# A change to a kernel

A Trainium2 kernel in raw Bass. Each change is traced through the code before it is run; then its result is given, and at the end why.

## The inputs

From the reference program:

~~~python
kernel_name = 'mk_cond_seq_d2_seqx_r4_622d43'
~~~

The reference program's inputs, by name, type and shape:

~~~text
x: float32 [8, 256, 512]
itok_B_17_1546: int32 [8]
itok_B_1_2: int32 [8]
_lenS: int32 [8]
L0_cond_Wq: float32 [512, 512]
L0_cond_Wk: float32 [512, 512]
L0_cond_Wv: float32 [512, 512]
L0_cond_Wp: float32 [512, 512]
L0_cond_bp: float32 [512]
L0_cond_cW1: float32 [512, 2048]
L0_cond_cb1: float32 [2048]
L0_cond_cW2: float32 [2048, 512]
L0_cond_cb2: float32 [512]
L0_cond_mW1: float32 [1024, 2048]
L0_cond_mb1: float32 [2048]
L0_cond_mW2: float32 [2048, 512]
L0_cond_mb2: float32 [512]
L1_cond_W_down: float32 [3, 512, 256]
L1_cond_b_down: float32 [3, 256]
L1_cond_W_up: float32 [3, 256, 512]
L1_cond_b_up: float32 [3, 512]
L1_cond_ln_w: float32 [3, 512]
L1_cond_ln_b: float32 [3, 512]
~~~

## The kernel

This version passes the check below. Parts that the changes do not touch are left out, as marked.

~~~python
from contextlib import ExitStack
import concourse.bass as bass
from concourse import mybir
F32 = mybir.dt.float32
F32R = mybir.dt.float32r
I32 = mybir.dt.int32
ACT = mybir.ActivationFunctionType
ALU = mybir.AluOpType
AX_X = mybir.AxisListType.X
P = 128
LN_EPS = 1e-5
KB = 1024
def build(nc, x, codes, experts, Wq, Wk, Wv, Wp, bp, cW1, cb1, cW2, cb2, mW1, mb1, mW2, mb2,
          W_down, b_down, W_up, b_up, ln_w, ln_b, out):
    B, T, V = x.shape
    H = cW1.shape[1]
    E, _, BN = W_down.shape
    SEQ = 2
    TB = SEQ * T
    NB = B // SEQ
    NBAT = NB // 2
    KT = V // P
    TT = TB // P
# ... lines 24 to 26 left out
    NQ = H // (2 * P)
# ... lines 28 to 30 left out
    x_rows = x.rearrange("b t v -> (b t) v")
# ... lines 32 to 43 left out
    proj_hi = nc.dram_tensor("proj_hi", (P, 2, KT * V), F32, kind="Internal").ap()
    proj_lo = nc.dram_tensor("proj_lo", (P, 2, KT * V), F32, kind="Internal").ap()
    pre_d = nc.dram_tensor("pre_d", (NQ - 3, P, 4 * TB), F32, kind="Internal").ap()
    xt_d = nc.dram_tensor("xt_d", (2, P, KT * TB), F32, kind="Internal").ap()
    BIAS = ((bp, V), (cb1, H), (cb2, V), (mb1, H), (mb2, V))
# ... lines 49 to 54 left out
    with ExitStack() as ctx:
        sb = lambda name, shape, dt=F32: ctx.enter_context(nc.sbuf_tensor(name, shape, dt))
        sem = lambda name: ctx.enter_context(nc.semaphore(name))
        arena = sb("arena", [P, 220 * 256])
        base = nc.sbuf_base - 220 * KB
        at = lambda name, off, shape, dt=F32: nc.alloc_sbuf_tensor_at(name, shape, dt, offset=base + off)
        X0, Y0, W1H, W1R, W2R, SB0, ACC0, R0, S0 = (k * KB for k in (0, 56, 112, 144, 152, 160, 184, 200, 216))
        ident = sb("ident", [P, P])
# ... lines 63 to 88 left out
        ta_hi = at("ta_hi", X0, [P, 7, 2, TB], F32R)
        ta_lo = at("ta_lo", X0 + 28 * KB, [P, 7, 2, TB], F32R)
        tc_hi = at("tc_hi", Y0, [P, 7, 2, TB], F32R)
        tc_lo = at("tc_lo", Y0 + 28 * KB, [P, 7, 2, TB], F32R)
        hid_hi = [at(f"hid_hi{i}", o, [P, 2, 2, 2, TB], F32R) for i, o in enumerate((Y0, X0))]
        hid_lo = [at(f"hid_lo{i}", o + 16 * KB, [P, 2, 2, 2, TB], F32R) for i, o in enumerate((Y0, X0))]
        w2_hi = [at(f"w2_hi{i}", o + 32 * KB, [P, 2, 2, V], F32R) for i, o in enumerate((Y0, X0))]
        w2_lo = [at(f"w2_lo{i}", o + 40 * KB, [P, 2, 2, V], F32R) for i, o in enumerate((Y0, X0))]
        w1_hi = [at(f"w1_hi{i}", W1H + o * KB, [P, 7, 2, P], F32R) for i, o in enumerate((18, 0))]
        w1_lo = [at(f"w1_lo{i}", W1H + (o + 7) * KB, [P, 7, 2, P], F32R) for i, o in enumerate((18, 0))]
        s_f = at("s_f", S0, [P, 4, 2, P])
        s_g = at("s_g", X0 + 52 * KB, [P, 4, 2, P])
        w1_raw = at("w1_raw", W1R, [P, 2, KT, 2 * P])
        w2_raw = at("w2_raw", W2R, [P, 2, 2, V])
# ... lines 103 to 109 stand in the diff
        y_lo = [at(f"y_lo{i}", o, [P, KT, TB], F32R) for i, o in enumerate((X0 + 40 * KB, Y0 + 40 * KB))]
        probs = at("probs", X0 + 48 * KB, [P, 2, TT, T])
        aw_hi = [at(f"aw_hi{i}", Y0 + o * KB, [P, KT * V], F32R) for i, o in enumerate((0, 16))]
        aw_lo = [at(f"aw_lo{i}", Y0 + o * KB, [P, KT * V], F32R) for i, o in enumerate((8, 24))]
        pT_hi = [at(f"pT_hi{i}", o, [P, SEQ, TS * T], F32R) for i, o in enumerate((Y0 + 48 * KB, SB0))]
        pT_lo = [at(f"pT_lo{i}", o, [P, SEQ, TS * T], F32R) for i, o in enumerate((Y0 + 52 * KB, SB0 + 4 * KB))]
# ... lines 116 to 122 stand in the diff
        wk_raw = at("wk_raw", Y0 + 32 * KB, [P, KT, V])
        wv_raw = at("wv_raw", ACC0, [P, KT, V])
        wp_raw = at("wp_raw", ACC0 + 8 * KB, [P, KT, V])
        wt_hi = [at(f"wt_hi{i}", X0 + 16 * i * KB, [P, KT, V], F32R) for i in range(3)]
        wt_lo = [at(f"wt_lo{i}", X0 + (16 * i + 8) * KB, [P, KT, V], F32R) for i in range(3)]
        wp_hi = at("wp_hi", SB0, [P, KT, V], F32R)
        wp_lo = at("wp_lo", SB0 + 8 * KB, [P, KT, V], F32R)
        bias_rows = at("bias_rows", SB0 + 16 * KB, [P, P])
        e_raw = [at(f"e_raw{k}", o, [P, 2, EW]) for k, o in enumerate((W1R, W2R, X0 + 48 * KB))]
        pair = lambda name, off, shape, size: (at(name + "h", off, shape, F32R), at(name + "l", off + size * KB, shape, F32R))
        e_at = {o: pair(f"e{k}", o, [P, SEQ, EW], 8) for k, o in enumerate((SB0, R0, Y0, Y0 + 16 * KB))}
        e_dn = [e_at[o] for o in (SB0, SB0, R0, SB0)]
        e_up = [e_at[o] for o in (R0, R0, Y0, Y0 + 16 * KB)]
        xp = [pair(f"xp{k}", o, [P, KT, TB], 8) for k, o in enumerate((W1H, Y0, Y0 + 32 * KB, W1H))]
        h3 = [pair(f"h3{k}", o, [P, MT, TB], 4) for k, o in enumerate((X0 + 48 * KB, X0 + 32 * KB, W1H + 16 * KB,
                                                                      SB0 + 16 * KB))]
        gel = [at(f"gel{k}", o, [P, MT, TB]) for k, o in enumerate((S0, X0 + 40 * KB, W1H + 24 * KB, S0))]
        ln_p = [at(f"ln_p{k}", o, [P, SEQ, 2, V]) for k, o in enumerate((W2R, Y0, Y0 + 48 * KB, X0))]
        z_last = at("z_last", R0, [P, SEQ, TT, V])
        def z_tile(n, t):
            if n >= 2 * NBAT - 2:
                return z_last[:, n % 2, t, :]
            return acc[:, t, n % 2 * TB:(n % 2 + 1) * TB]
        ps = [ctx.enter_context(nc.psum_tensor(f"bank{i}", [P, 512], F32)) for i in range(8)]
# ... lines 147 to 153 stand in the diff
        w2_in = [sem(f"w2_in{s}") for s in range(2)]
        e_in = [[sem(f"e_in{t}_{s}") for s in range(2)] for t in range(3)]
        pre_in = [sem(f"pre_in{s}") for s in range(3)]
        pre_out = [sem(f"pre_out{s}") for s in range(3)]
        ln_in = [sem(f"ln_in{s}") for s in range(2)]
        stored = [sem(f"stored{s}") for s in range(2)]
# ... lines 160 to 166 stand in the diff
            sem(n) for n in ("wtr_hi", "wp_h", "fold_hi", "y_h", "v_h", "pT_h", "exp_done", "w1_h1",
                             "w1_h2", "w2_h", "e_h", "xp_h", "h3_h", "t_hi"))
        wtr_lo, wp_l, fold_lo, x_l, y_l, v_l, pT_l, w1_l1, w1_l2, w2_l, e_l, xp_l, h3_l, t_lo = (
            sem(n) for n in ("wtr_lo", "wp_l", "fold_lo", "x_l", "y_l", "v_l", "pT_l", "w1_l1", "w1_l2", "w2_l",
                             "e_l", "xp_l", "h3_l", "t_lo"))
        s1_done, s2_done, s5_done, c11_done, c12_done, c22_done, c21_done = (sem(n) for n in (
            "s1_done", "s2_done", "s5_done", "c11_done", "c12_done", "c22_done", "c21_done"))
        g_done = {k: sem(f"g{k}_done") for k in ("11", "12", "22", "21")}
        hid_h = {k: sem(f"hid_h{k}") for k in ("11", "12", "22", "21")}
        hid_l = {k: sem(f"hid_l{k}") for k in ("11", "12", "22", "21")}
        s_step, t_step, evac, resid_done, clip_done = (sem(n) for n in (
            "s_step", "t_step", "evac", "resid_done", "clip_done"))
        consts, iotas, ident_ready, bias_ready, ids_step, ids_ready, cb_step = (sem(n) for n in (
            "consts", "iotas", "ident_ready", "bias_ready", "ids_step", "ids_ready", "cb_step"))
        max_done, nmax_done, rinv_done, probs_done = (sem(n) for n in (
            "max_done", "nmax_done", "rinv_done", "probs_done"))
        sum_done, nmean_done, ssq_done = sem("sum_done"), sem("nmean_done"), sem("ssq_done")
        st_done, ag_done, ve_done, rstd_done, z_cent = (sem(n) for n in (
            "st_done", "ag_done", "ve_done", "rstd_done", "z_cent"))
        phase_of = lambda i: i // NQ
        chunk_of = lambda i: (i + NQ - 3) % NQ if i >= 2 * NQ else i % NQ
        quad = lambda b, i: QB * b + i
        has_l2 = lambda i: 0 <= i < QB and phase_of(i) != 1
        l2_of = lambda b, i: RB * b + (i if i < NQ else i - NQ)
        T_ORDER = ("B11", "B21", "T1", "B22", "T2", "T3", "T4")
# ... lines 192 to 198 stand in the diff
        TILE = {"11": (0, 0, 0), "12": (0, 1, 1), "22": (1, 1, 2), "21": (1, 0, 3)}
        def mm3(dst, w_h, w_l, a_h, a_l, start, stop, **kw):
            nc.tensor.matmul(dst, w_l, a_h, start=start, stop=False, **kw)
            nc.tensor.matmul(dst, w_h, a_h, start=False, stop=False, **kw)
            return nc.tensor.matmul(dst, w_h, a_l, start=False, stop=stop, **kw)
        raws = ((wq_raw, wq_in), (wk_raw, wk_in), (wv_raw, wv_in))
        T_SEQ = ((0, 0), (1, 0), (0, 1), (1, 1), (0, 2), (1, 2), (0, 3), (1, 3), (2, 0), (2, 1), (2, 2), (2, 3))
        def load_weight_tile(queue, i, d):
            dst, landed = raws[i]
            cols = slice(d * P, (d + 1) * P)
            queue.dma_start(dst[:, :, cols], square[i][:, :, cols]).then_inc(landed[d], 16)
        def pe_prologue(pe):
            pe.wait_ge(ident_ready, 1)
            for _ in range(8):
                nc.tensor.transpose(ps[7][:, 0:P], ident[:, :], ident[:, :])
            def weight_tile(c):
                i, d = T_SEQ[c]
                src, landed = raws[i]
# ... lines 217 to 219 left out
                for k in range(KT):
                    last = nc.tensor.transpose(ps[4 + c % 4][:, k * P:(k + 1) * P], src[:, k, d * P:(d + 1) * P],
                                               ident[:, :])
                last.then_inc(wtr_mm, 1)
            def fold_scores(d):
                pe.wait_ge(wtr_lo, 2 * d + 2)
                for m in range(KT):
                    last = mm3(ps[m][:, :], wt_hi[0][:, d, m * P:(m + 1) * P], wt_lo[0][:, d, m * P:(m + 1) * P],
                               wt_hi[1][:, d, :], wt_lo[1][:, d, :], d == 0, d == KT - 1)
                    if d == KT - 1:
                        last.then_inc(fold_mm, 1)
            def fold_values(m):
                for k in range(KT):
                    if m == 0:
                        pe.wait_ge(wtr_lo, 3 * KT)
                        pe.wait_ge(wp_l, k // 2 + 1)
                    last = mm3(ps[4 + m][:, :], wt_hi[2][:, k, m * P:(m + 1) * P], wt_lo[2][:, k, m * P:(m + 1) * P],
                               wp_hi[:, k, :], wp_lo[:, k, :], k == 0, k == KT - 1)
                last.then_inc(fold_mm, 1)
# ... lines 239 to 243 left out
            fold_scores(1)
            for c in range(8, 12):
                weight_tile(c)
            fold_scores(2)
# ... lines 248 to 273 stand in the diff
                pe.wait_ge(c21_done, QB - 1)
                pe.wait_ge(c11_done, QB - 1)
            elif n == 3:
                pe.wait_ge(c12_done, QB)
            steps = [(k, range(KT)) for k in range(KT)]
# ... lines 279 to 286 stand in the diff
                for j in tiles:
                    if k == 0 and n == 0:
                        pe.wait_ge(fold_lo, KT + j + 1)
                    elif k == 0 and n == 1:
# ... lines 291 to 295 left out
                    w = slice(k * V + j * P, k * V + (j + 1) * P)
                    last = mm3(ps[Y_BANK[n] + j][:, :], aw_hi[0][:, w], aw_lo[0][:, w], x_hi[:, i, k, :],
                               x_lo[:, i, k, :], k == 0, k == KT - 1)
                    if k == KT - 1:
                        last.then_inc(y_mm[j], 1)
        def pe_scores(pe, n):
# ... lines 302 to 310 stand in the diff
                    pe.wait_ge(y_l, 12 + (2, 3, 0, 1).index(t) + 1)
                elif t < 2:
                    pe.wait_ge(h3_l, 2 + t + 1)
                else:
                    pe.wait_ge(z_cent, t + 1)
                seq = slice(t // TS * T, (t // TS + 1) * T)
                for k in range(KT):
                    last = mm3(ps[S_BANK[n] + t][:, 0:T], y_hi[i][:, k, t * P:(t + 1) * P],
                               y_lo[i][:, k, t * P:(t + 1) * P], x_hi[:, i, k, seq], x_lo[:, i, k, seq],
                               k == 0, k == KT - 1)
                last.then_inc(s_mm, 1)
        def pe_values(pe, n):
            b, i = divmod(n, 2)
            if i == 0:
                if b:
                    pe.wait_ge(aw_in[1], 32)
                else:
                    pe.wait_ge(fold_lo, 2 * KT)
            for t in range(TT):
# ... lines 330 to 338 left out
                for k in range(KT):
                    last = mm3(ps[V_BANK[n] + t][:, :], x_hi[:, i, k, t * P:(t + 1) * P],
                               x_lo[:, i, k, t * P:(t + 1) * P], aw_hi[1][:, k * V:(k + 1) * V],
                               aw_lo[1][:, k * V:(k + 1) * V], k == 0, k == KT - 1)
                last.then_inc(v_mm, 1)
        def pe_probs_T(pe, n):
            i = n % 2
            for b in range(SEQ):
# ... lines 347 to 351 left out
                for u in range(TS):
                    for s in range(TS):
                        last = nc.tensor.transpose(ps[2 * i + b][:, u * T + s * P:u * T + (s + 1) * P],
                                                   probs[:, i, b * TS + s, u * P:(u + 1) * P], ident[:, :])
                last.then_inc(pT_mm, 1)
        def pe_attend(pe, n):
            i = n % 2
            bank0 = 0 if i else 4
            for b in range(SEQ):
                pe.wait_ge(pT_l, 2 * n + b + 1)
                for e in range(KT):
# ... lines 363 to 366 left out
                    for u in range(TS):
                        w = b * TS + u
                        last = mm3(ps[bank0 + e][:, b * T:(b + 1) * T], vv_hi[i][:, w, e * P:(e + 1) * P],
                                   vv_lo[i][:, w, e * P:(e + 1) * P], pT_hi[i][:, b, u * T:(u + 1) * T],
                                   pT_lo[i][:, b, u * T:(u + 1) * T], u == 0, u == TS - 1)
                    if b == SEQ - 1:
                        last.then_inc(pv_mm[e], 1)
# ... lines 374 to 391 left out
        def pe_down(pe, n, parts=(0, 1)):
# ... lines 393 to 396 left out
            for m, s in sorted(by_part, key=lambda a: a[1]) if n == 2 * NBAT - 1 else by_part:
# ... lines 398 to 407 left out
                for k in range(KT):
# ... lines 409 to 411 left out
                    last = mm3(ps[b0 + m][:, s * T:(s + 1) * T], d_hi[:, s, w], d_lo[:, s, w],
                               p_hi[:, k, s * T:(s + 1) * T], p_lo[:, k, s * T:(s + 1) * T],
                               k == 0, k == KT - 1)
                if s == SEQ - 1:
                    last.then_inc(down_mm, 1)
        def pe_up(pe, n):
# ... lines 418 to 437 left out
            def up_tile(t):
# ... lines 439 to 442 left out
                for m in range(MT):
                    w = slice(m * V, (m + 1) * V)
                    last = mm3(ps[b0 + t][:, :], t_hi3[:, m, tok], t_lo3[:, m, tok], u_hi[:, s, w],
                               u_lo[:, s, w], False, True, skip_group_check=True)
                last.then_inc(up_mm, 1)
# ... lines 448 to 452 left out
        def pe_mlp(pe, b):
            def l1(i, bank, w, t, start):
# ... lines 455 to 458 left out
                for k in range(2):
                    last = mm3(ps[BANKS[i % 2][bank]][:, :], w1_hi[i % 2][:, W_NO[w], k, :],
# ... lines 461 to 463 left out
            def first(i, which):
                g = quad(b, i)
                if which == 1:
# ... lines 467 to 469 left out
                    else:
                        pe.wait_ge(ao_done[0], 2 * b + 1 + i)
                    l1(i, 0, "A11", "B11", True).then_inc(p1_mm, 1)
                elif which == 2:
                    if i >= 2:
                        pe.wait_ge(c11_done, g - 1)
                    else:
                        pe.wait_ge(ao_done[1], 2 * b + 1 + i)
                    l1(i, 1, "A12", "B21", True).then_inc(p2_mm, 1)
                elif which == 5:
# ... lines 480 to 482 left out
                    else:
                        pe.wait_ge(ao_done[3 - i], 2 * b + 2)
# ... lines 485 to 502 left out
            def l2(i, k):
                r = l2_of(b, i)
                reg, slot = phase_of(i) // 2, r % 2
# ... lines 506 to 515 left out
                else:
                    pe.wait_ge(ao_done[2 + k], 2 * b + 1)
                for c in range(2):
                    w = slice(j * P, (j + 1) * P)
                    last = mm3(ps[6 + k % 2][:, :], w2_hi[reg][:, slot, c, w], w2_lo[reg][:, slot, c, w],
                               hid_hi[reg][:, slot, c, t, :], hid_lo[reg][:, slot, c, t, :], c == 0, c == 1)
                last.then_inc(l2_mm, 1)
# ... lines 523 to 547 left out
        def act_copy(dst, src):
            return nc.scalar.activation(dst, src, ACT.Copy)
# ... lines 550 to 552 left out
        def act_w1_first(act, b, i, part):
# ... lines 554 to 556 left out
            if part == 0:
# ... lines 558 to 560 left out
                elif i:
                    for e in range(KT):
                        act.wait_ge(pv_mm[e], 2 * b + 1)
                elif b:
                    act.wait_ge(p3_mm, QB * b)
                act_copy(w1_hi[i % 2][:, 0, :, :], a11).then_inc(w1_h1, 1)
                act_copy(w1_hi[i % 2][:, 1, :, :], a12).then_inc(w1_h1, 1)
            else:
                act.wait_ge(s_step, 4 * g + 3)
                act_copy(w1_hi[i % 2][:, 2:4, :, :], sf[:, 0:2, :, :]).then_inc(w1_h1, 1)
        def act_w1_second(act, b, i):
# ... lines 572 to 574 left out
            act_copy(w1_hi[i % 2][:, 4, :, :], raw_blocks(i)[3]).then_inc(w1_h2, 1)
            act.wait_ge(s_step, 4 * g + 4)
            act_copy(w1_hi[i % 2][:, 5:7, :, :], (s_g if i == 1 else s_f)[:, 2:4, :, :]).then_inc(w1_h2, 1)
        def act_w2(act, b, i):
# ... lines 579 to 584 left out
            act_copy(w2_hi[phase_of(i) // 2][:, r % 2, :, :], w2_raw[:, r % 2, :, :]).then_inc(w2_h, 1)
# ... lines 586 to 593 left out
        def act_s(act, b, i, which):
# ... lines 595 to 599 left out
            act_copy(sbc[:, i % 3, tile, :], ps[BANKS[i % 2][bank]][:, :]).then_inc(done, 1)
        def act_evac(act, b, k):
# ... lines 602 to 604 left out
            dst = acc[:, j, t * TB:(t + 1) * TB]
# ... lines 606 to 608 left out
            nc.scalar.activation(dst[:, 0:T], bank[:, 0:T], ACT.Identity, bias=cb_all[:, 2 * b + t, j, 0:1])
            nc.scalar.activation(dst[:, T:TB], bank[:, T:TB], ACT.Identity, bias=cb_all[:, 2 * b + t, j, 1:2])\
                .then_inc(evac, 1)
        def act_c21_copy(act, b, i):
            act_slot_free(act, b, i, "21")
            act.wait_ge(p4_mm, quad(b, i) + 1)
            act_copy(sbc[:, i % 3, 3, :], ps[BANKS[i % 2][0]][:, :]).then_inc(c21_done, 1)
        def act_gelu(act, b, i, key):
# ... lines 617 to 620 left out
            dst = sbc[:, i % 3, tile, :]
            if key == "21" and phase_of(i) == 0:
                act_slot_free(act, b, i, key)
                act.wait_ge(p4_mm, g + 1)
                last = nc.scalar.activation(dst, ps[BANKS[i % 2][0]][:, :], ACT.Gelu, **kw)
                last.then_inc(c21_done, 1)
# ... lines 627 to 629 left out
            nc.scalar.activation(dst, dst, ACT.Gelu, **kw).then_inc(g_done[key], 1)
        def act_hid(act, b, i, key):
# ... lines 632 to 642 left out
            else:
                act.wait_ge(proj_out, 64)
            act_copy(hid_hi[reg][:, r % 2, c, t, :], sbc[:, i % 3, tile, :]).then_inc(hid_h[key], 1)
# ... lines 646 to 648 left out
        def t_source(which, name):
# ... lines 650 to 652 left out
            return acc[:, 2 * (int(name[1]) - 1):2 * int(name[1]), tok * TB:(tok + 1) * TB]
# ... lines 654 to 657 left out
        def act_t(act, b, which, name):
# ... lines 659 to 663 left out
            else:
                for e in (0, 1) if name[1] == "1" else (2, 3):
                    act.wait_ge(ao_done[e], 2 * b + int(name[2]))
            act_copy(hi[:, T_NO[name], :, :], t_value(which, name)).then_inc(t_hi, 1)
        def act_x_hi(act, n):
            if n >= 2:
                act.wait_ge(xf_done, 4 * n + 4)
# ... lines 671 to 682 stand in the diff
                act_copy(dst(k), ps[bank0 + k][:, :]).then_inc(done, 1)
        def act_y(act, n):
            for j in (2, 3, 0, 1) if n == 3 else range(KT):
                act.wait_ge(y_mm[j], n + 1)
                act_copy(y_hi[n % 2][:, j, :], ps[Y_BANK[n] + j][:, :]).then_inc(y_h, 1)
        def act_exps(act, n):
            i = n % 2
            for t in range(TT):
                act.wait_ge(nmax_done, TT * n + t + 1)
                nc.scalar.activation(probs[:, i, t, :], ps[S_BANK[n] + t][:, 0:T], ACT.Exp, bias=nmx[:, t:t + 1], scale=SCALE,
                                     accum_out=rsum[:, t:t + 1]).then_inc(exp_done, 1)
        def act_probs_T(act, n):
            i = n % 2
            for b in range(SEQ):
                act.wait_ge(pT_mm, 2 * n + b + 1)
                act_copy(pT_hi[i][:, b, :], ps[2 * i + b][:, :]).then_inc(pT_h, 1)
        def act_ao(act, n):
# ... lines 700 to 702 left out
            for e in range(KT):
                act.wait_ge(pv_mm[e], n + 1)
                nc.scalar.activation(ao[:, n % 2, e, :], ps[(0 if n % 2 else 4) + e][:, :], ACT.Identity,
                                     bias=bias[:, BP + e:BP + e + 1]).then_inc(ao_done[e], 1)
        def act_expert_piece(act, bb, k):
# ... lines 708 to 710 left out
            if n == 0:
                if part:
                    act.wait_ge(x_l, 16)
                    act.wait_ge(xd_out, 32)
# ... lines 715 to 722 left out
            elif n == 2:
                if part:
                    act.wait_ge(p3_mm, QB * NBAT)
                else:
                    act.wait_ge(resid_done, 2 * NBAT)
# ... lines 728 to 732 left out
            dst = (e_up if part else e_dn)[n][0]
            act_copy(dst[:, s, :], e_raw[E_STAGE[bb][k]][:, s, :]).then_inc(e_h, 1)
        def act_xp(act, n):
            bb, pp = divmod(n, 2)
            for j in range(KT):
                act.wait_ge(clip_done, 4 * n + j + 1)
                if j == 0:
                    if n == 1:
                        for y in y_mm:
# ... lines 742 to 744 left out
                act_copy(xp[n][0][:, j, :], acc[:, j, pp * TB:(pp + 1) * TB]).then_inc(xp_h, 1)
        def act_up_bias(act, n):
            bb, pp = divmod(n, 2)
            for j in range(KT):
                act.wait_ge(xp_l, 4 * n + j + 1)
                for s in range(SEQ):
                    c0 = (2 * n + s) * KT + j
                    part = acc[:, j, pp * TB + s * T:pp * TB + (s + 1) * T]
                    last = nc.scalar.activation(part, part, ACT.Identity, bias=bu_all[:, c0:c0 + 1])
                last.then_inc(xb_done, 1)
        def act_down(act, n, parts=(0, 1)):
            bb, pp = divmod(n, 2)
            bank0 = (0, 4, 0, 2)[n]
            for m in parts:
# ... lines 759 to 769 left out
                for s in range(SEQ):
                    c0 = (2 * n + s) * MT + m
                    cols = slice(s * T, (s + 1) * T)
                    bank = ps[bank0 + m]
                    nc.scalar.activation(h3[n][0][:, m, cols], bank[:, cols], ACT.Gelu, bias=bd_all[:, c0:c0 + 1])
                    last = nc.scalar.activation(gel[n][:, m, cols], bank[:, cols], ACT.Gelu,
                                                bias=bd_all[:, c0:c0 + 1])
                last.then_inc(h3_h, 1)
# ... lines 778 to 842 left out
        def act_prologue(act):
            act.dma_start(exp_i[:, :], row_of(experts)).then_inc(experts_in, 16)
            for c, (i, d) in enumerate(T_SEQ):
                act.wait_ge(wtr_mm, c + 1)
                act_copy(wt_hi[i][:, d, :], ps[4 + c % 4][:, :]).then_inc(wtr_hi, 1)
                if c == 1:
                    for (src, n), off in zip(BIAS, offs):
                        act.dma_start(bias_rows[off:off + n // P, :], src.rearrange("(r p) -> r p", p=P)).then_inc(bias_in, 16)
# ... lines 851 to 859 stand in the diff
                                                 tiles)
            if b:
                act_x_hi(act, n)
                act_xp(act, n - 2)
                act_expert_piece(act, b - 1, 0)
                act_expert_piece(act, b - 1, 1)
# ... lines 866 to 881 stand in the diff
            if b:
                act_xp(act, n - 1)
                act_expert_piece(act, b - 1, 4)
                act_expert_piece(act, b - 1, 5)
# ... lines 886 to 935 left out
        A_NO = {pt: c for c, pt in enumerate(A_STAT)}
        def act_stats(act):
            for c, (pp, t) in enumerate(A_STAT):
# ... lines 939 to 943 left out
                nc.scalar.activation(nmean[:, col], ssum[:, col], ACT.Copy, scale=-1.0 / V).then_inc(nmean_done, 1)
# ... lines 945 to 953 left out
        sub = lambda dst, a, hi: nc.vector.tensor_tensor(dst, a, hi.bitcast(F32), ALU.subtract)
        def dve_y(dve, n):
            for c, j in enumerate((2, 3, 0, 1) if n == 3 else range(KT)):
                dve.wait_ge(y_h, 4 * n + c + 1)
                sub(y_lo[n % 2][:, j, :], ps[Y_BANK[n] + j][:, :], y_hi[n % 2][:, j, :]).then_inc(y_l, 1)
        def dve_tiles(dve, hi_sem, n0, bank0, hi, lo, lo_sem, tiles=range(4)):
            for k in tiles:
                dve.wait_ge(hi_sem, n0 + k + 1)
                sub(lo(k), ps[bank0 + k][:, :], hi(k)).then_inc(lo_sem, 1)
# ... lines 963 to 976 left out
        def dve_w1_first(dve, b, i, parts=(0, 1, 2)):
            g = quad(b, i)
            a11, a12, _, _ = raw_blocks(i)
            for p in parts:
                dve.wait_ge(w1_h1, 3 * g + p + 1)
                if p < 2:
                    sub(w1_lo[i % 2][:, p, :, :], (a11, a12)[p], w1_hi[i % 2][:, p, :, :]).then_inc(w1_l1, 1)
# ... lines 984 to 986 left out
        def dve_w1_second(dve, b, i):
            g = quad(b, i)
            dve.wait_ge(w1_h2, 2 * g + 1)
            sub(w1_lo[i % 2][:, 4, :, :], raw_blocks(i)[3], w1_hi[i % 2][:, 4, :, :]).then_inc(w1_l2, 1)
            dve.wait_ge(w1_h2, 2 * g + 2)
            sub(w1_lo[i % 2][:, 5:7, :, :], (s_g if i == 1 else s_f)[:, 2:4, :, :], w1_hi[i % 2][:, 5:7, :, :]).then_inc(w1_l2, 1)
        def dve_w2(dve, b, i):
# ... lines 994 to 996 left out
            sub(w2_lo[reg][:, r % 2, :, :], w2_raw[:, r % 2, :, :], w2_hi[reg][:, r % 2, :, :]).then_inc(w2_l, 1)
        def dve_s_pre(dve, b, i, which):
# ... lines 999 to 1006 left out
            dst = sbc[:, i % 3, tile, :]
            nc.vector.tensor_tensor(dst, ps[BANKS[i % 2][bank]][:, :], dst, ALU.add).then_inc(done, 1)
        in_count = lambda b, i: sum(1 for q in range(2 * NQ + 3, QB) if q % 3 == i % 3) * b + sum(
            1 for q in range(2 * NQ + 3, i + 1) if q % 3 == i % 3)
        def dve_c21_pre(dve, b, i):
# ... lines 1012 to 1014 left out
            dst = sbc[:, i % 3, 3, :]
            nc.vector.tensor_tensor(dst, ps[BANKS[i % 2][0]][:, :], dst, ALU.add).then_inc(c21_done, 1)
        def dve_c(dve, b, i, key):
# ... lines 1018 to 1023 left out
            dst = sbc[:, i % 3, tile, :]
            nc.vector.tensor_tensor(dst, ps[BANKS[i % 2][bank]][:, :], dst, ALU.add).then_inc(done, 1)
        def dve_hid(dve, b, i, key):
# ... lines 1027 to 1030 left out
            sub(hid_lo[reg][:, r % 2, c, t, :], sbc[:, i % 3, tile, :], hid_hi[reg][:, r % 2, c, t, :])\
                .then_inc(hid_l[key], 1)
        def dve_evac(dve, b, i, k):
# ... lines 1034 to 1036 left out
            dst = acc[:, j, t * TB:(t + 1) * TB]
# ... lines 1038 to 1041 left out
            if r % RB == NQ and k == 0:
                dve.wait_ge(resid_done, 2 * b + 2)
            if r % RB == RB - 1:
                nc.vector.scalar_tensor_tensor(out=dst, in0=bank[:, :], scalar=bias[:, MB2 + j:MB2 + j + 1], in1=dst,
                                               op0=ALU.add, op1=ALU.add).then_inc(evac, 1)
            else:
                nc.vector.tensor_tensor(dst, bank[:, :], dst, ALU.add).then_inc(evac, 1)
        def dve_t_sum(dve, b, which, name):
            a, c = {"T1": ("B12", "B11"), "T2": ("B22", "T1"), "T3": ("B22", "B12"), "T4": ("B21", "T2")}[name]
            n0 = 14 * b + 7 * which
            step = 8 * b + 4 * which
            if name == "T1":
                if which:
                    dve.wait_ge(evac, 8 * (RB * b + NQ))
                    dve.wait_ge(w2_l, RB * b + NQ)
# ... lines 1057 to 1063 stand in the diff
                    for e in (2, 3):
                        dve.wait_ge(ao_done[e], 2 * b + 2)
            elif name == "T3":
                dve.wait_ge(t_lo, n0 + T_NO["T1"] + 1)
                dve.wait_ge(t_step, step + 2)
# ... lines 1069 to 1072 left out
        def dve_t(dve, b, which, name):
# ... lines 1074 to 1076 left out
            sub(lo[:, k, :, :], t_value(which, name), hi[:, k, :, :]).then_inc(t_lo, 1)
        def dve_resid(dve, b, t):
            if t == 0:
                dve.wait_ge(t_hi, 14 * b + 14)
                dve.wait_ge(t_lo, 14 * b + 14)
                if b:
                    dve.wait_ge(xr_in, 32 * b)
                else:
                    dve.wait_ge(xf_done, 8)
            dst = acc[:, :, t * TB:(t + 1) * TB]
            nc.vector.tensor_tensor(dst, dst, xf[:, t, :, :], ALU.add).then_inc(resid_done, 1)
        def dve_clip(dve, n, tiles=range(4)):
            b, t = divmod(n, 2)
            for j in tiles:
                dve.wait_ge(evac, 8 * (RB * b + RB - 1) + KT * t + j + 1)
                dst = acc[:, j, t * TB:(t + 1) * TB]
                nc.vector.tensor_scalar(dst, dst, 0.0, 1.0, ALU.max, ALU.min).then_inc(clip_done, 1)
# ... lines 1094 to 1105 stand in the diff
                dve.wait_ge(max_done, TT * n + t + 1)
                nc.vector.tensor_scalar_mul(nmx[:, t:t + 1], mx[:, t:t + 1], -SCALE).then_inc(nmax_done, 1)
            for t in range(TT):
                dve.wait_ge(s_mm, TT * n + t + 1)
                if n:
                    dve.wait_ge(exp_done, TT * n)
                nc.vector.reduce_max(mx[:, t:t + 1], ps[S_BANK[n] + t][:, 0:T], AX_X).then_inc(max_done, 1)
# ... lines 1113 to 1121 left out
        def dve_probs_T(dve, n):
            i = n % 2
            for b in range(SEQ):
                dve.wait_ge(pT_h, 2 * n + b + 1)
                sub(pT_lo[i][:, b, :], ps[2 * i + b][:, :], pT_hi[i][:, b, :]).then_inc(pT_l, 1)
        def dve_expert_piece(dve, bb, k):
# ... lines 1128 to 1130 left out
            sub(lo[:, s, :], e_raw[E_STAGE[bb][k]][:, s, :], hi[:, s, :]).then_inc(e_l, 1)
        def dve_xp(dve, n, tiles=range(4)):
            pp = n % 2
            for j in tiles:
                dve.wait_ge(xp_h, 4 * n + j + 1)
                sub(xp[n][1][:, j, :], acc[:, j, pp * TB:(pp + 1) * TB], xp[n][0][:, j, :]).then_inc(xp_l, 1)
        def dve_h3(dve, n, parts=(0, 1)):
            for m in parts:
                dve.wait_ge(h3_h, 2 * n + m + 1)
                sub(h3[n][1][:, m, :], gel[n][:, m, :], h3[n][0][:, m, :]).then_inc(h3_l, 1)
        def dve_norm(dve, n, halves=(0, 1)):
            bb, pp = divmod(n, 2)
            bank0 = 0 if pp else 4
# ... lines 1144 to 1146 left out
            for h in halves:
                tiles = (2 * h, 2 * h + 1)
                for t in tiles:
                    dve.wait_ge(up_mm, 4 * n + t + 1)
                    nc.vector.bn_stats(stat[:, t, :], ps[bank0 + t][:, :]).then_inc(st_done, 1)
                for t in tiles:
# ... lines 1153 to 1158 left out
                for t in tiles:
                    nc.vector.scalar_tensor_tensor(out=z_tile(n, t), in0=ps[bank0 + t][:, :], scalar=mv[:, t, 0:1],
# ... lines 1161 to 1163 left out
                for t in tiles:
# ... lines 1165 to 1168 left out
        R_TILE = ((0, 2), (0, 3), (1, 0), (1, 1), (1, 3), (1, 2))
        R_NO = {pt: 4 * NBAT - 3 + c + 1 for c, pt in enumerate(R_TILE)}
        def dve_eps_last(dve, pp, t):
            one = slice(t, t + 1)
            if (pp, t) in A_NO:
                col = slice(TT * pp + t, TT * pp + t + 1)
                dve.wait_ge(ssq_done, A_NO[(pp, t)] + 1)
                nc.vector.tensor_scalar(veps[:, one], ssq[:, col], 1.0 / V, LN_EPS, ALU.mult, ALU.add).then_inc(ve_done, 1)
# ... lines 1177 to 1218 left out
        def dve_prologue(dve):
# ... lines 1220 to 1227 left out
            dve.wait_ge(ident_ready, 1)
            for c, (i, d) in enumerate(T_SEQ):
                dve.wait_ge(wtr_hi, c + 1)
                sub(wt_lo[i][:, d, :], ps[4 + c % 4][:, :], wt_hi[i][:, d, :]).then_inc(wtr_lo, 1)
            for h in range(2):
# ... lines 1233 to 1246 stand in the diff
            nc.vector.tensor_copy(codes_f[:, :], codes_i[:, :]).then_inc(cb_step, 1)
            nc.vector.tensor_copy(feat_f[:, :], feat_i[:, :]).then_inc(cb_step, 1)
            dve.wait_ge(cb_step, 2)
            dve.wait_ge(bias_ready, 3)
            for k in range(KT):
                nc.vector.tensor_scalar(cb_all[:, :, k, :], codes_f[:, :].rearrange("p (n s) -> p n s", s=SEQ),
                                        feat_f[:, k:k + 1], bias[:, CB2 + k:CB2 + k + 1], ALU.is_equal, ALU.add)\
                    .then_inc(cb_step, 1)
            dve.wait_ge(cb_step, 2 + KT)
        def dve_attention(dve, b):
# ... lines 1257 to 1268 stand in the diff
                dve_x_lo(dve, n + 1)
            dve_y(dve, n)
# ... lines 1271 to 1276 stand in the diff
                dve_expert_piece(dve, b - 1, 3)
            dve_y(dve, n + 1)
            if b:
                dve_xp(dve, n - 1)
# ... lines 1281 to 1384 left out
        def dve_mlp(dve, b):
            for it in range(QB + 2):
# ... lines 1387 to 1461 left out
                if turn:
                    dve_x_lo(dve, 2 * b + 2, (2,))
                if blocks:
                    dve_x_blocks(dve, blocks[0], blocks[1])
# ... lines 1466 to 1474 left out
                if turn:
                    dve_x_lo(dve, 2 * b + 2, (3,))
# ... lines 1477 to 1484 left out
                if blocks:
                    dve_x_blocks(dve, blocks[0], blocks[1] + 1)
# ... lines 1487 to 1506 left out
        def pool_program(pool):
            nc.gpsimd.memset(ident[:, :], 0.0).then_inc(iotas, 1)
            nc.gpsimd.iota(feat_i[:, :], pattern=[[P, KT]], base=0, channel_multiplier=1).then_inc(iotas, 1)
            pool.wait_ge(iotas, 2)
            nc.gpsimd.affine_select(out=ident[:, :], in_=ident[:, :], compare_op=ALU.not_equal, fill=1.0, base=0,
# ... lines 1512 to 1515 left out
            for n in range(NB - 1):
                last = (halves[0],) + tuple(singles[t] for _, t in R_TILE)
                for c, part in enumerate(halves if n < NB - 2 else last):
# ... lines 1519 to 1522 left out
        def load_w1(sp, b, i):
            g = quad(b, i)
            src = (cw1[:, 0:KT, :], mw1[:, 0:KT, :], mw1[:, KT:2 * KT, :])[phase_of(i)]
            c = chunk_of(i) * 2 * P
            sp.dma_start(w1_raw[:, i % 2, :, :], src[:, :, c:c + 2 * P]).then_inc(w1_in[i % 2], 16)
        def load_w2(sp, b, i):
            r = l2_of(b, i)
# ... lines 1530 to 1544 stand in the diff
            e = expert_id(sp, 4 * bb + 2 * pp + s)
            if part:
                sp.dma_start(e_raw[stage][:, s, :].rearrange("p (k n) -> p k n", k=MT),
                             up_v[:, bass.ds(e * MT, MT), :]).then_inc(e_in[stage][s], 16)
            else:
                sp.dma_start(e_raw[stage][:, s, :].rearrange("p (k n) -> p k n", k=KT),
                             down_v[:, bass.ds(e * KT, KT), :]).then_inc(e_in[stage][s], 16)
        def load_norm(sp, n):
            bb, pp = divmod(n, 2)
            for s in range(SEQ):
                e = expert_id(sp, 4 * bb + 2 * pp + s)
                for i, src in enumerate(ln_v):
                    sp.dma_start(ln_p[n][:, s, i, :], src[bass.ds(e, 1), :].to_broadcast([P, V])).then_inc(ln_in[pp], 16)
        def store_pair(sp, n):
            bb, pp = divmod(n, 2)
            for t in range(TT):
                sp.wait_ge(z_done[pp], 4 * bb + t + 1)
                sp.dma_start(out_rows[n * TB + t * P:n * TB + (t + 1) * P, :], z_tile(n, t)).then_inc(stored[pp], 16)
        def sync_mlp(sp, b):
            for it in range(QB + 2):
# ... lines 1565 to 1581 left out
                if b and it == 4:
                    sp.wait_ge(up_mm, 8 * b)
                    sp.wait_ge(xd_out, 32 * b)
                    for t in range(2):
                        sp.dma_start(xf[:, t, :, :].rearrange("p k n -> p (k n)"), xt_d[t, :, :]).then_inc(xr_in, 16)
# ... lines 1587 to 1594 left out
                if 2 * NQ + 3 <= j < QB:
                    for key in ("11", "12", "22", "21"):
                        sp.wait_ge(hid_l[key], l2_of(b, j - 3) + 1)
                    src = NQ + chunk_of(j)
                    sp.wait_ge(pre_out[src % 3], 16 * pre_count(b, src))
                    sp.dma_start(sbc[:, j % 3, :, :].rearrange("p c n -> p (c n)"), pre_d[chunk_of(j), :, :])\
                        .then_inc(pre_in[j % 3], 16)
                if b + 1 < NBAT and it in (2 * NQ + 2, 2 * NQ + 5):
                    c = (it - 2 * NQ - 2) // 3
                    sp.wait_ge(p3_mm, QB * b + 2 * NQ)
                    if c:
                        sp.wait_ge(xf_done, 12)
                        sp.dma_start(xt_d[0, :, :], xf[:, 0, :, :].rearrange("p k n -> p (k n)")).then_inc(xd_out, 16)
                    load_x_blocks(sp, 2 * b + 2 + c)
                if b + 1 < NBAT and it == 2 * NQ + 8:
                    sp.wait_ge(xf_done, 16)
                    sp.dma_start(xt_d[1, :, :], xf[:, 1, :, :].rearrange("p k n -> p (k n)")).then_inc(xd_out, 16)
        def sync_program(sp):
# ... lines 1613 to 1631 stand in the diff
                sp.dma_start(proj_lo[:, slot, :], aw_lo[slot][:, :].bitcast(F32)).then_inc(proj_out, 16)
            sync_mlp(sp, 0)
            for b in range(1, NBAT):
                sp.wait_ge(w2_l, RB * b)
                sp.wait_ge(w1_l2, 2 * QB * b)
# ... lines 1637 to 1639 left out
                sp.wait_ge(proj_out, 64)
                half = KT * V // 2
                for h in range(2):
                    cols = slice(h * half, (h + 1) * half)
                    sp.dma_start(aw_hi[0][:, cols].bitcast(F32), proj_hi[:, 0, cols]).then_inc(aw_in[2 * h], 16)
                    sp.dma_start(aw_lo[0][:, cols].bitcast(F32), proj_lo[:, 0, cols]).then_inc(aw_in[2 * h], 16)
                sp.dma_start(aw_hi[1][:, :].bitcast(F32), proj_hi[:, 1, :]).then_inc(aw_in[1], 16)
                sp.dma_start(aw_lo[1][:, :].bitcast(F32), proj_lo[:, 1, :]).then_inc(aw_in[1], 16)
# ... lines 1648 to 1713 left out
~~~

## The check

Each version is built for the chip and then run in the instruction-level simulator with its race detector on. The run must end, and the outputs must be finite and agree with the reference within bounds. A version can fail by a data race, a semaphore race, a deadlock, NaN or inf, wrong values, a read of memory that it has not written, or a refusal by the build. The simulator fills memory that was never written with NaN and refuses most reads of bytes that still belong to an earlier tile. The race detector takes semaphore waits and drains, with what follows from them, as order. Queue order serves between TensorE's matmuls and transposes, except in the row-tile case below; on another engine it does not order a compute instruction's write after an earlier compute instruction's read, whatever the distance. It also counts as data races, when nothing orders them, two engines on one PSUM bank and 32-partition quadrant, reads included; two matmuls from different row tiles of one tiling mode into one bank and quadrant; and two Pool instructions in which different Q7 cores both read or both write the same 16 partitions, the cores being counted from each operand's start partition. A wait on an engine's compute instruction covers its earlier compute instructions. Most reads of SBUF or PSUM bytes last written under another tensor's name are refused, padding included.

## Change 1, to the kernel above

~~~diff
--- before.py
+++ after.py
@@ -103,7 +103,7 @@
         sbc = at("sbc", SB0, [P, 3, 4, TB])
         acc = at("acc", ACC0, [P, KT, 2 * TB])
         xf = at("xf", R0, [P, 2, KT, TB])
-        x_blk = at("x_blk", X0 + 48 * KB, [P, KT * TB])
+        x_blk = [at(f"x_blk{i}", o, [P, KT * TB]) for i, o in enumerate((W2R, X0 + 48 * KB))]
         x_hi = at("x_hi", X0, [P, 2, KT, TB], F32R)
         x_lo = at("x_lo", X0 + 16 * KB, [P, 2, KT, TB], F32R)
         y_hi = [at(f"y_hi{i}", o, [P, KT, TB], F32R) for i, o in enumerate((X0 + 32 * KB, Y0 + 32 * KB))]
@@ -116,7 +116,6 @@
         vv_hi = [at(f"vv_hi{i}", o, [P, TT, V], F32R) for i, o in enumerate((W1H, SB0 + 8 * KB))]
         vv_lo = [at(f"vv_lo{i}", o, [P, TT, V], F32R) for i, o in enumerate((W1H + 8 * KB, SB0 + 16 * KB))]
         ao = at("ao", ACC0, [P, 2, KT, TB])
-        x_raw = at("x_raw", W2R, [P, TT, V])
         sjunk = at("sjunk", X0 + 24 * KB, [P, 5, 2, V])
         t_f = at("t_f", W2R, [P, 2, 2, TB])
         wq_raw = at("wq_raw", W1R, [P, KT, V])
@@ -147,7 +146,8 @@
         wq_in, wk_in, wv_in = ([sem(f"w{w}_in{t}") for t in range(KT)] for w in "qkv")
         wp_in, bias_in, codes_in, experts_in, bd_in = (sem(n) for n in (
             "wp_in", "bias_in", "codes_in", "experts_in", "bd_in"))
-        proj_out, x_in, xd_out, xr_in = sem("proj_out"), sem("x_in"), sem("xd_out"), sem("xr_in")
+        proj_out, xd_out, xr_in = sem("proj_out"), sem("xd_out"), sem("xr_in")
+        x_in = [sem(f"x_in{i}") for i in range(2)]
         aw_in = [sem(f"aw_in{s}") for s in range(3)]
         bu_in, xf_done, xb_done = sem("bu_in"), sem("xf_done"), sem("xb_done")
         w1_in = [sem(f"w1_in{s}") for s in range(2)]
@@ -160,7 +160,7 @@
         wtr_mm, fold_mm, bias_mm, v_mm, s_mm, pT_mm, down_mm, up_mm, l2_mm = (sem(n) for n in (
             "wtr_mm", "fold_mm", "bias_mm", "v_mm", "s_mm", "pT_mm", "down_mm", "up_mm",
             "l2_mm"))
-        tr_mm, y_mm, pv_mm, x_h, ao_done = ([sem(f"{n}{k}") for k in range(KT)] for n in ("tr_mm", "y_mm", "pv_mm", "x_h", "ao_done"))
+        y_mm, pv_mm, x_h, ao_done = ([sem(f"{n}{k}") for k in range(KT)] for n in ("y_mm", "pv_mm", "x_h", "ao_done"))
         z_done = [sem(f"z_done{p}") for p in range(2)]
         p1_mm, p2_mm, p3_mm, p4_mm, p5_mm, p6_mm, p7_mm = (sem(f"p{i}_mm") for i in range(1, 8))
         wtr_hi, wp_h, fold_hi, y_h, v_h, pT_h, exp_done, w1_h1, w1_h2, w2_h, e_h, xp_h, h3_h, t_hi = (
@@ -192,7 +192,7 @@
         T_NO = {n: k for k, n in enumerate(T_ORDER)}
         W_NO = {n: k for k, n in enumerate(("A11", "A12", "S1", "S2", "A22", "S3", "S4"))}
         BANKS = ((4, 5, 3), (0, 1, 2))
-        TR_BANK, Y_BANK, S_BANK, V_BANK = (0, 0, 0, 4), (4, 4, 4, 0), (0, 0, 0, 4), (4, 4, 0, 4)
+        Y_BANK, S_BANK, V_BANK = (4, 4, 4, 0), (0, 0, 0, 4), (4, 4, 0, 4)
         E_STAGE = ((0, 0, 0, 0, 0, 0, 0, 0), (0, 0, 1, 1, 2, 2, 0, 0))
         E_LANDS = ((1, 1, 2, 2, 3, 3, 4, 4), (5, 5, 1, 1, 1, 1, 6, 6))
         E_RANK = ((0, 1, 2, 3, 4, 5, 6, 7), (0, 1, 4, 5, 2, 3, 6, 7))
@@ -248,26 +248,13 @@
             fold_scores(3)
             fold_values(0)
             fold_values(1)
-            pe.wait_ge(fold_lo, KT)
+            fold_values(2)
+            fold_values(KT - 1)
+        def pe_bias(pe):
             pe.wait_ge(bias_in, 16 * len(BIAS))
             pe.wait_ge(bd_in, 16 * B)
             pe.wait_ge(bu_in, 16 * B)
             nc.tensor.transpose(ps[3][:, 0:NCOL], bias_rows[0:NCOL, :], ident[0:NCOL, 0:NCOL]).then_inc(bias_mm, 1)
-            fold_values(2)
-            pe_tr(pe, 0)
-            fold_values(KT - 1)
-        def pe_tr(pe, n, tiles=range(4)):
-            pe.wait_ge(x_in, 16 * (n + 1))
-            for k in tiles:
-                if n == 0:
-                    if k == KT - 1:
-                        pe.wait_ge(bias_ready, 3)
-                else:
-                    pe.wait_ge(xf_done, 4)
-                for t in range(TT):
-                    last = nc.tensor.transpose(ps[TR_BANK[n] + k][:, t * P:(t + 1) * P],
-                                               x_raw[:, t, k * P:(k + 1) * P], ident[:, :])
-                last.then_inc(tr_mm[k], 1)
         def pe_y(pe, n):
             b, i = divmod(n, 2)
             if n == 2:
@@ -279,8 +266,8 @@
             if n == 3:
                 steps = [(0, (2, 3)), (1, (2, 3)), (0, (0, 1)), (1, (0, 1)), (2, (2, 3, 0, 1)), (3, (2, 3, 0, 1))]
             for k, tiles in steps:
-                if n == 0 and k == 2:
-                    pe_tr(pe, n + 1)
+                if n == 1 and k == 2:
+                    pe_bias(pe)
                 pe.wait_ge(x_l, 4 * n + k + 1)
                 if n == 2 and k % 2 == 0:
                     pe.wait_ge(aw_in[k], 32)
@@ -302,9 +289,8 @@
             i = n % 2
             pe.wait_ge(y_l, 4 * n + 4)
             for t in range(TT):
-                if n == 0:
-                    pe.wait_ge(x_l, 4 + t + 1)
-                    pe.wait_ge(xf_done, 4 + t + 1)
+                if n == 0 and t == TT - 1:
+                    pe.wait_ge(bias_ready, 3)
                 elif n == 1:
                     pe.wait_ge(exp_done, t + 1)
                 elif n == 2:
@@ -671,12 +657,8 @@
                 act.wait_ge(l2_mm, 8 * (RB - 3 + n))
             for k in range(KT):
                 if n < 2:
-                    act.wait_ge(tr_mm[k], n + 1)
-                act_copy(x_hi[:, n % 2, k, :], xf[:, n % 2, k, :] if n >= 2 else ps[TR_BANK[n] + k][:, :]).then_inc(x_h[k], 1)
-        def act_x_copy(act, n):
-            for k in range(KT):
-                act.wait_ge(x_l, 4 * n + k + 1)
-                act_copy(xf[:, n % 2, k, :], ps[TR_BANK[n] + k][:, :]).then_inc(xf_done, 1)
+                    act.wait_ge(xf_done, 4 * n + k + 1)
+                act_copy(x_hi[:, n % 2, k, :], xf[:, n % 2, k, :]).then_inc(x_h[k], 1)
         def act_tiles(act, landed, n0, bank0, dst, done, tiles=range(4)):
             for k in tiles:
                 act.wait_ge(landed, n0 + k + 1)
@@ -851,9 +833,11 @@
             act.wait_ge(wp_in, 16)
             for h in range(2):
                 act_copy(wp_hi[:, 2 * h:2 * h + 2, :], wp_raw[:, 2 * h:2 * h + 2, :]).then_inc(wp_h, 1)
-            for slot, bank0, tiles in ((0, 0, range(KT)), (1, 4, range(KT - 1))):
-                act_tiles(act, fold_mm, slot * KT, bank0,
-                          lambda k: aw_hi[slot][:, k * V:(k + 1) * V], fold_hi, tiles)
+            act_tiles(act, fold_mm, 0, 0, lambda k: aw_hi[0][:, k * V:(k + 1) * V], fold_hi)
+            values = lambda tiles: act_tiles(act, fold_mm, KT, 4, lambda k: aw_hi[1][:, k * V:(k + 1) * V], fold_hi, tiles)
+            values((0,))
+            act_x_hi(act, 0)
+            values(range(1, KT))
         def act_attention(act, b):
             n = 2 * b
             v_tiles = lambda i, tiles: act_tiles(act, v_mm, 4 * (n + i), V_BANK[n + i], lambda k: vv_hi[i][:, k, :], v_h,
@@ -866,16 +850,10 @@
                 act_up_bias(act, n - 2)
                 act_x_hi(act, n + 1)
             else:
-                act_x_hi(act, n)
-                act_tiles(act, fold_mm, KT, 4, lambda k: aw_hi[1][:, k * V:(k + 1) * V], fold_hi, (KT - 1,))
-                act_x_copy(act, n)
                 act_x_hi(act, n + 1)
             act_y(act, n)
             if b:
                 act_down(act, n - 2)
-            else:
-                act_x_copy(act, n + 1)
-            if b:
                 act_expert_piece(act, b - 1, 2)
                 act_expert_piece(act, b - 1, 3)
             act_y(act, n + 1)
@@ -1057,7 +1035,6 @@
                 else:
                     for e in (0, 1):
                         dve.wait_ge(ao_done[e], 2 * b + 2)
-                    dve.wait_ge(tr_mm[KT - 1], 2)
             elif name == "T2":
                 dve.wait_ge(t_step, step + 1)
                 if which == 0:
@@ -1094,12 +1071,13 @@
         def dve_x_lo(dve, n, tiles=range(4)):
             for k in tiles:
                 dve.wait_ge(x_h[k], n + 1)
-                src = xf[:, n % 2, k, :] if n >= 2 else ps[TR_BANK[n] + k][:, :]
-                sub(x_lo[:, n % 2, k, :], src, x_hi[:, n % 2, k, :]).then_inc(x_l, 1)
+                sub(x_lo[:, n % 2, k, :], xf[:, n % 2, k, :], x_hi[:, n % 2, k, :]).then_inc(x_l, 1)
         def dve_x_blocks(dve, n, k):
-            dve.wait_ge(x_in, 32 + 256 * (n - 1))
-            dve.wait_ge(resid_done, 2)
-            nc.vector.transpose(xf[:, n % 2, k, :], x_blk[:, k * TB:(k + 1) * TB]).then_inc(xf_done, 1)
+            dve.wait_ge(x_in[n % 2], 256 * (n // 2 + 1))
+            if n >= 2:
+                dve.wait_ge(resid_done, 2)
+            src = x_blk[0 if n == 0 else 1]
+            nc.vector.transpose(xf[:, n % 2, k, :], src[:, k * TB:(k + 1) * TB]).then_inc(xf_done, 1)
         def dve_softmax(dve, n):
             i = n % 2
             def shift(t):
@@ -1233,14 +1211,22 @@
                 dve.wait_ge(wp_h, h + 1)
                 sub(wp_lo[:, 2 * h:2 * h + 2, :], wp_raw[:, 2 * h:2 * h + 2, :], wp_hi[:, 2 * h:2 * h + 2, :]).then_inc(wp_l, 1)
             cols = lambda k: slice(k * V, (k + 1) * V)
-            for slot, bank0, tiles in ((0, 0, range(KT)), (1, 4, (0, 1))):
-                dve_tiles(dve, fold_hi, slot * KT, bank0, lambda k: aw_hi[slot][:, cols(k)],
-                          lambda k: aw_lo[slot][:, cols(k)], fold_lo, tiles)
+            dve_tiles(dve, fold_hi, 0, 0, lambda k: aw_hi[0][:, cols(k)], lambda k: aw_lo[0][:, cols(k)], fold_lo)
+            values = lambda tiles: dve_tiles(dve, fold_hi, KT, 4, lambda k: aw_hi[1][:, cols(k)],
+                                             lambda k: aw_lo[1][:, cols(k)], fold_lo, tiles)
+            for k in range(KT):
+                dve_x_blocks(dve, 0, k)
+            values((0,))
+            dve_x_lo(dve, 0)
+            values(range(1, KT))
+            for k in range(KT):
+                dve_x_blocks(dve, 1, k)
+            dve_x_lo(dve, 1)
+        def dve_bias(dve):
             dve.wait_ge(bias_mm, 1)
             nc.vector.tensor_copy(bias[:, :], ps[3][:, 0:NROW]).then_inc(bias_ready, 1)
             nc.vector.tensor_copy(bd_all[:, :], ps[3][:, BD:BU]).then_inc(bias_ready, 1)
             nc.vector.tensor_copy(bu_all[:, :], ps[3][:, BU:NCOL]).then_inc(bias_ready, 1)
-            dve_tiles(dve, fold_hi, KT, 4, lambda k: aw_hi[1][:, cols(k)], lambda k: aw_lo[1][:, cols(k)], fold_lo, (2,))
         def dve_columns(dve):
             dve.wait_ge(codes_in, 16)
             dve.wait_ge(iotas, 2)
@@ -1257,12 +1243,7 @@
             n = 2 * b
             v_tiles = lambda i, tiles: dve_tiles(dve, v_h, 4 * (n + i), V_BANK[n + i], lambda k: vv_hi[i][:, k, :],
                                                  lambda k: vv_lo[i][:, k, :], v_l, tiles)
-            if b == 0:
-                dve_x_lo(dve, n)
-                dve_tiles(dve, fold_hi, KT, 4, lambda k: aw_hi[1][:, k * V:(k + 1) * V],
-                          lambda k: aw_lo[1][:, k * V:(k + 1) * V], fold_lo, (KT - 1,))
-                dve_x_lo(dve, n + 1)
-            else:
+            if b:
                 dve_xp(dve, n - 2)
                 dve_expert_piece(dve, b - 1, 0)
                 dve_expert_piece(dve, b - 1, 1)
@@ -1271,6 +1252,7 @@
             if b:
                 dve_h3(dve, n - 2)
             if b == 0:
+                dve_bias(dve)
                 dve_columns(dve)
             else:
                 dve_expert_piece(dve, b - 1, 2)
@@ -1530,15 +1512,13 @@
             src = mw2 if phase_of(i) else cw2
             c = 2 * chunk_of(i)
             sp.dma_start(w2_raw[:, r % 2, :, :], src[:, c:c + 2, :]).then_inc(w2_in[r % 2], 16)
-        def load_x(sp, n):
-            sp.dma_start(x_raw[:, :, :], x_rows[n * TB:(n + 1) * TB, :].rearrange("(t p) v -> p t v", p=P))\
-                .then_inc(x_in, 16)
         def load_x_blocks(sp, n):
             rows = x_rows[n * TB:(n + 1) * TB, :].rearrange("(c t) (k f) -> t k c f", t=32, k=KT)
+            dst = x_blk[0 if n == 0 else 1]
             for q in range(4):
                 for k in range(KT):
-                    sp.dma_start(x_blk[32 * q:32 * q + 32, k * TB:(k + 1) * TB].rearrange("p (c f) -> p c f", f=32),
-                                 rows[:, k, :, 32 * q:32 * q + 32]).then_inc(x_in, 16)
+                    sp.dma_start(dst[32 * q:32 * q + 32, k * TB:(k + 1) * TB].rearrange("p (c f) -> p c f", f=32),
+                                 rows[:, k, :, 32 * q:32 * q + 32]).then_inc(x_in[n % 2], 16)
         def load_piece(sp, bb, k):
             pp, part, s = k // 4, k // 2 % 2, k % 2
             stage = E_STAGE[bb][k]
@@ -1613,19 +1593,17 @@
             for i, d in T_SEQ:
                 load_weight_tile(sp, i, d)
             sp.dma_start(wp_raw[:, :, :], square[3]).then_inc(wp_in, 16)
+            load_x_blocks(sp, 0)
+            load_x_blocks(sp, 1)
             sp.wait_ge(ids_ready, 1)
             for b in range(B):
                 e = expert_id(sp, b)
                 sp.dma_start(bias_rows[BD + b * MT:BD + (b + 1) * MT, :], bdown_v[bass.ds(e * MT, MT), :]).then_inc(bd_in, 16)
                 sp.dma_start(bias_rows[BU + b * KT:BU + (b + 1) * KT, :], bup_v[bass.ds(e * KT, KT), :]).then_inc(bu_in, 16)
-            load_x(sp, 0)
             sp.dma_start(codes_i[:, :], row_of(codes).to_broadcast([P, B])).then_inc(codes_in, 16)
             sp.wait_ge(wtr_mm, 2 * KT)
             load_w1(sp, 0, 0)
             load_w1(sp, 0, 1)
-            for k in range(KT):
-                sp.wait_ge(tr_mm[k], 1)
-            load_x(sp, 1)
             sp.wait_ge(fold_lo, 2 * KT)
             for slot in range(2):
                 sp.dma_start(proj_hi[:, slot, :], aw_hi[slot][:, :].bitcast(F32)).then_inc(proj_out, 16)
~~~

### Trace

1. Hunks in order.
   - `x_blk` becomes two tensors: `x_blk0` at W2R, `x_blk1` at X0+48 KB.
   - `x_raw` is removed.
   - `x_in` becomes two semaphores.
   - `tr_mm` and `TR_BANK` are removed.
   - PE: `pe_tr` goes, and the bias transpose moves to `pe_bias`, called in `pe_y` at n=1, k=2. `pe_scores(0)` waits `bias_ready` only at t=3.
   - ACT: `act_x_hi` reads `xf` for every n and `act_x_copy` goes. The prologue puts `act_x_hi(0)` after value tile 0.
   - DVE: T1 loses its `tr_mm` wait. `dve_x_lo` reads `xf`. `dve_x_blocks` serves n=0 and 1. The prologue is reordered, and `dve_bias` runs after `dve_y(0)`.
   - SP: `load_x` goes, `load_x_blocks(0)` and `(1)` are issued early, and the `tr_mm` waits go.

2. Sizes. V=512 and KT=4. `pT` copies fill a 512-column bank, so TB=512, T=256, TT=4. Each `x_blk` is 4\*512\*4 = 8 KB. `x_blk0` covers 152-160 KB and `x_blk1` covers 48-56 KB. `xf` covers 200-216 KB, `x_hi` 0-16 and `x_lo` 16-32.

3. Do the early loads hit live prologue data? `wt` pairs cover 0-48, `wk_raw` 88-96, `wq_raw` 144-152, `wv_raw` 184-192, `wp_raw` 192-200, `wp_hi/lo` 160-176, and `bias_rows` starts at 176. Nothing printed occupies 48-56, 152-160 or 200-216 at that time. All three regions are free.

4. Layout of the loaded blocks. Partition 32q+t, column k\*512+32c+f receives x[32c+t, 128k+32q+f]. The Trainium skill's VectorE page says the DVE transpose works on independent 32x32 blocks. The result is partition 32q+f, column 32c+t, which is feature 128k+32q+f at token 32c+t. That is exactly the transposed x the matmuls need. Both operands are SBUF fp32.

5. `x_in` counts. Each load makes 16 DMAs of 16, so 256. The waits are n=0: `x_in[0]`≥256; n=1: `x_in[1]`≥256; n=2: `x_in[0]`≥512; n=3: `x_in[1]`≥512. Could n=2's increments meet n=0's wait? They are issued after `p3_mm` reaches QB\*b+2\*NQ, long after PE consumed `x_l` derived from that wait. For n=3, SP first waits `xf_done` 12, which also frees the shared `x_blk1`. Each wait needs the full total. No race on either.

6. Overwrite of the weight transposes. `x_hi[:,0]` lands on `wt_hi0` (0-8) and `x_lo[:,0]` on `wt_hi1` (16-24). ACT first runs `act_tiles(act, fold_mm, 0, 0, ...)`, which waits `fold_mm` 1..4. Those increments come from `fold_scores(3)`, the last reader of pairs 0 and 1. DVE writes `x_lo` after `dve.wait_ge(x_h[k], n + 1)`, which inherits this. `fold_values` reads only pair 2 (32-48), untouched until `act_y`, which waits `y_mm`. Ordered.

7. DVE prologue against ACT prologue, checked for a cycle.
   - DVE: fold tiles 0..3 (`fold_hi` 1..4), four transposes (`xf_done` 1..4, needing only `x_in[0]`), value tile 0 (`fold_hi` 5), `x_lo(0)` (`x_h[k]`≥1), value tiles 1..3, transposes for n=1 (`xf_done` 5..8), `x_lo(1)`.
   - ACT: fold tiles, value tile 0 (`fold_mm` 5), `x_hi(0)` (`xf_done` 1..4), values 1..3 (`fold_mm` 6..8), then `x_hi(1)` (`xf_done` 5..8).
   - PE `fold_values(m)` waits only at m=0, on `wtr_lo` 12 and `wp_l`, both produced before.
   - SP issues the x loads before `ids_ready`.
   
   Every requirement points backward, so there is no cycle here.

8. `pe_y(0)`: k=0, tile j waits `fold_lo` 5+j, so bank 4+j has been read by both ACT and DVE. `x_l` k+1 covers `x_lo(0)`. The last wait, `fold_lo` 8, also shows that banks 0..3 were evacuated.

9. Bias in bank 3. Is the removed `pe.wait_ge(fold_lo, KT)` covered? `pe_bias` follows `pe_y(0)` with `fold_lo` 8, so yes. `pe_y(1)` has its open groups in banks 4..7, so a transpose into bank 3 does not disturb their written bits, which the Trainium skill's PSUM page ties to one bank. `bias_rows` at 176 KB is next overwritten by `vv_lo1`, which depends on later `v_mm`, so the delayed read is safe.

10. Deadlock question: `pe_scores(0)` at t=3 waits `bias_ready` 3, while `pe_bias` sits in `pe_y(1)`. If scores(0) preceded y(1), this would hang. The caller's order is left out. However, a printed scores branch waits `y_l` at `12 + (2, 3, 0, 1).index(t) + 1`. With `Y_BANK[3]`=0 and `S_BANK[2]`=0, that branch is scores(2) waiting for y(3)'s evacuation. It needs `pe_y(3)` issued earlier, so the order is y(n), y(n+1), scores(n). With that order PE reaches `pe_bias` before scores(0). DVE waits `bias_mm` after `dve_y(0)`, and `pe_y(1)` up to k=2 needs nothing later than `dve_y(0)` and `x_l`≤6, both already produced. No hang.

11. Bank 3 afterwards: `dve_bias` makes three reads and reaches `bias_ready` 3 before PE overwrites at t=3. Banks 0..2 have no other pending reader since `pe_tr` is gone. ACT's reads of `bias` in `act_ao` follow `pv_mm`, behind that PE wait.

12. Removed `tr_mm` wait in T1: `t_f` lies over `x_blk0` at W2R. The last reader of `x_blk0` is now the DVE transpose. VectorE queue order alone would not cover the later write, but the transposes increment `xf_done`, ACT waits on it before `x_h`, and DVE waits `x_h` in `dve_x_lo(0)`. Closed.

13. `probs` over `x_blk1`: `act_exps` follows `act_x_hi(1)`, which waits `xf_done` 8, so all transposes from `x_blk1` are done.

14. `xf` afterwards: `dve_resid` waits `xf_done` 8, the same total as before. `dve_x_blocks` for n=2 keeps `resid_done` 2 before overwriting. ACT's reads of `xf` for n=0 and 1 are closed by DVE's `x_h` waits. Residual values are exact x, as before.

15. SP tail: `load_w1` still follows `wtr_mm` 8, which frees `wq_raw`. `fold_lo` 8 still gates the projection stores. The waits before the first `load_w2` are left out; the printed lines show no early write to W2R.

16. Weighing: counts, regions and waits all close. The riskiest new access is the bank 3 scores write behind the moved bias transpose, closed by `pe.wait_ge(bias_ready, 3)` with the y-before-scores order from step 10. The forecast is a pass, with residual risk in the omitted callers.

Verdict before the run: it passes the check (chance of passing: 87 in 100).

### Result

The version deadlocked.

~~~text
DeadlockException: Deadlock detected!
simulate(): machine quiescent with 76 timeline(s) still parked — deadlock:
  core 0 I-1124: parked on SemWait { wait: SyncWait { sync_type: semaphore, id: 250, ant_name: Some("ve_done"), wait_mode: sem_ge_imm, wait_value: Some(1), wait_reg: None }, receive_overhead_ns: 35 }
  core 0 I-1229: parked on SemWait { wait: SyncWait { sync_type: semaphore, id: 242, ant_name: Some("nmax_done"), wait_mode: sem_ge_imm, wait_value: Some(1), wait_reg: None }, receive_overhead_ns: 8 }
[cut]
~~~

## Trying a fix

The message is cut. Of the two lines shown, `nmax_done` at 1 is what `act_exps(0)` waits for at t=0; `ve_done` at 1 belongs to a later norm and is likely only a consequence. `nmax_done` needs `dve_softmax(0)`, which needs `s_mm`, incremented by `pe_scores(0)`. Change 1 turned `if n == 0:` into `if n == 0 and t == TT - 1:` at the head of an elif chain. For n=0, t=0 fails that test, n == 1 and n == 2, and reaches `elif t < 2:`, so PE waits `h3_l` 2+0+1 = 3. `h3_l` comes from the expert phase, behind this attention. At t=2 it would likewise wait `z_cent` 3. A repair must keep n=0 out of the later branches while retaining the t=3 bias wait; nesting the t test at the chain's head does both.

~~~diff
--- before.py
+++ after.py
@@ -290,6 +290,7 @@
             pe.wait_ge(y_l, 4 * n + 4)
             for t in range(TT):
-                if n == 0 and t == TT - 1:
-                    pe.wait_ge(bias_ready, 3)
+                if n == 0:
+                    if t == TT - 1:
+                        pe.wait_ge(bias_ready, 3)
                 elif n == 1:
                     pe.wait_ge(exp_done, t + 1)
~~~

With n=0 taking its own branch, tiles 0 to 2 need only `y_l` 4, and the last tile also needs `bias_ready` 3. Banks 0 to 3 are evacuated by `fold_lo` 8, waited for in `pe_y(0)`, so no order is lost. No count or byte range changes. The remaining risk is a second fault hidden by the hang, mainly an omitted wait before the first `load_w2` into W2R or in a caller; the printed orders make a pass likely. Chance of passing: 87 in 100.

The patched version passed the check.

The run confirms the cause and that no second fault lay behind it in the simulator; the patched version was not run on a chip. The patch cures the fault: n = 0 again has its own branch, and the wait for `bias_ready` stays at the last tile. It adds no order and gives up neither an overlap nor a part of the change. The printed code shows no other place to mend.

## Why change 1 failed

The deciding rule is Python's branch selection, from the code: an `elif` is tested whenever the arms above it are false. Before the change, a bare `if n == 0:` claimed all four tiles and kept the expert waits away from the first pair, in which `dve_attention` skips `dve_h3`. A chip would hang too: the Trainium skill's page on debugging hangs lists unsatisfiable semaphore waits as a cause.

The trace in hindsight. Step 1 is true in saying that `pe_scores(0)` waits `bias_ready` only at t=3, but it does not say which arm the other three tiles take. No step ran t = 0, 1, 2 through the rest of the chain. Step 10 quoted the n = 2 branch of this chain but used it only to infer the order of y and scores. The lines printed right after that branch would have shown the stop.

Step 10's "No hang" is therefore false. Step 11 let PE arrive at t = 3, and steps 11 and 16 leaned on `pe.wait_ge(bias_ready, 3)`, which PE never reaches in the failing version. Step 16's claim that the waits all close, and its forecast of a pass, are false for the same reason. The order y before scores, the `x_in` totals and the memory overlaps in the other steps are not contradicted by the runs, and the patched version keeps those lines.

To carry over. When a change adds a condition to one arm of an `if`/`elif` chain that chooses waits, run every excluded case down the remaining arms and check who raises the semaphore it now waits on.
